# A change to a kernel

A Trainium2 kernel in raw Bass. Each change is traced through the code before it is run; then its result is given, and at the end why.

## The inputs

From the reference program:

~~~python
kernel_name = 'mk_perceiver_d1_seqx_r2_49ff15'
~~~

The reference program's inputs, by name, type and shape:

~~~text
x: float32 [1, 512, 512]
ctx_768: float32 [1, 8192, 384]
L0_xattn_Wq: float32 [512, 1024]
L0_xattn_Wk: float32 [384, 1024]
L0_xattn_Wv: float32 [384, 1024]
L0_xattn_Wo: float32 [1024, 512]
L0_xattn_bo: float32 [512]
L0_attn_Wq: float32 [512, 512]
L0_attn_Wk: float32 [512, 512]
L0_attn_Wv: float32 [512, 512]
L0_attn_Wo: float32 [512, 512]
L0_ffn_router_w: float32 [512, 8]
L0_ffn_w_in: float32 [8, 512, 512]
L0_ffn_b_in: float32 [8, 512]
L0_ffn_w_out: float32 [8, 512, 512]
L0_ffn_b_out: float32 [8, 512]
~~~

## The kernel

This version passes the check below. Parts that the changes do not touch are left out, as marked.

~~~python
import math
from contextlib import ExitStack
import concourse.bass as bass
import numpy as np
from concourse import mybir
F32 = mybir.dt.float32
F16 = mybir.dt.float16
ALU = mybir.AluOpType
ACT = mybir.ActivationFunctionType
X_AXIS = mybir.AxisListType.X
P = 128
D = 512
T = 512
QT = T // P
DT = D // P
EPS = 1e-5
NKEY = 8192
CTX = 384
CT = CTX // P
HX = 16
DH = 64
PAIRS = HX // 2
CHUNK = 2048
NCHUNK = NKEY // CHUNK
KB = CHUNK // P
DUOS = KB // 2
STEPS = 2 * DUOS
KT = CHUNK // 512
VW = 2 * DH + 1
CTX_SCALE = 16.0
W_SCALE = 256.0
KV_SCALE = 16.0
Q_SCALE = 16.0
P_SCALE = 256.0
M_UNIT = 64.0
KV_EVAC = KV_SCALE / (CTX_SCALE * W_SCALE)
EXP_SCALE = 1.0 / (Q_SCALE * KV_SCALE * math.sqrt(DH))
HS = 16
DS = D // HS
E = 8
H = 512
RING = 4
HEAD = 4
PSTEPS = NCHUNK * STEPS
KV_KEYS = 256
KV_JOBS = CHUNK // KV_KEYS
LAG = 2
def job_plan():
# ... lines 49 to 59 left out
    steps[STEPS - 1].append((("R", 0), False))
    steps[2].append((("R", 1), True))
    for s in steps:
        s.sort(key=lambda j: not j[1])
        kv = [j for j in s if j[0][0] in "KV"]
        rest = [j for j in s if j[0][0] not in "KV"]
        s[:] = rest[:1] + kv + rest[1:]
    return steps
PLAN = job_plan()
JOBS = sum(map(len, PLAN))
EARLY = [job for step in PLAN for job, late in step if not late]
LATE = JOBS - len(EARLY)
NUMBER = {job: n for n, (job, late) in enumerate(j for step in PLAN for j in step)}
FIRST_NUMBER = {job: LATE + n for n, job in enumerate(EARLY)}
LAST_NUMBER = {job: n for n, job in enumerate(j for step in PLAN for j, late in step if late)}
KV_ORDER = {job: n for n, job in enumerate(j for j in EARLY if j[0] in "KV")}
LAST_MAX = [("M", h, QT - 1, KT - 1) for h in range(2)]
WK_STEP = STEPS - 2
assert JOBS % 2 == 0
def one_of(n):
    return slice(n, n + 1) if isinstance(n, int) else bass.ds(n, 1)
def layer_norm_rows(nc, dve, x, xn, stats, mv, rs, ln_step, root):
# ... lines 82 to 88 left out
    dve.wait_ge(ln_step, 2)
    nc.vector.tensor_scalar(rs[:, 0, :], mv[:, :, 1], EPS, None, ALU.add).then_inc(ln_step, 1)
    dve.wait_ge(root, 1)
    nc.vector.reciprocal(rs[:, 2, :], rs[:, 1, :]).then_inc(ln_step, 1)
    dve.wait_ge(ln_step, 4)
    nc.vector.tensor_tensor(rs[:, 3, :], rs[:, 2, :], rs[:, 2, :], ALU.mult).then_inc(ln_step, 1)
    dve.wait_ge(ln_step, 5)
    nc.vector.tensor_tensor(rs[:, 4, :], rs[:, 3, :], rs[:, 0, :], ALU.mult).then_inc(ln_step, 1)
    dve.wait_ge(ln_step, 6)
    nc.vector.tensor_scalar(rs[:, 5, :], rs[:, 4, :], -0.5, 1.5, ALU.mult, ALU.add).then_inc(ln_step, 1)
    dve.wait_ge(ln_step, 7)
    nc.vector.tensor_tensor(rs[:, 6, :], rs[:, 5, :], rs[:, 2, :], ALU.mult).then_inc(ln_step, 1)
    dve.wait_ge(ln_step, 8)
    for t in range(QT):
# ... lines 103 to 105 left out
LN_VAR = 3
LN_DONE = 9
def prologue(nc, a, dram, keep):
    with ExitStack() as ctx:
        sb = lambda name, shape, dt=F32: ctx.enter_context(nc.sbuf_tensor(name, shape, dt))
        sem = lambda name: ctx.enter_context(nc.semaphore(name))
        PIECE = 512
        NPIECE = NKEY // PIECE
# ... lines 114 to 122 left out
        ps = [ctx.enter_context(nc.psum_tensor(f"pp{i}", [P, 512], F32)) for i in range(4)]
# ... lines 124 to 131 left out
        with nc.Block() as block:
            @block.sync
            def _(sp):
                sp.dma_start(x[:], a["x"][0].rearrange("(t p) d -> p t d", p=P)).then_inc(x_loaded, 16)
                sp.dma_start(wq[:], a["L0_xattn_Wq"].rearrange("(k p) n -> p k n", p=P)).then_inc(wq_loaded, 16)
                for n in range(NPIECE):
                    if n >= 2:
                        sp.wait_ge(ctx_lo, n - 1)
                    sp.dma_start(raw[:, n % 2], a["ctxT"].rearrange("(k p) n -> p k n", p=P)[
                        :, :, n * PIECE:(n + 1) * PIECE]).then_inc(raw_loaded[n % 2], 16)
            @block.gpsimd
            def _(pool):
                nc.gpsimd.memset(keep.ident[:], 0.0).then_inc(ident_set, 1)
                nc.gpsimd.memset(keep.ident16[:], 0.0).then_inc(ident_set, 1)
                pool.wait_ge(ident_set, 2)
                for m in (keep.ident, keep.ident16):
                    nc.gpsimd.affine_select(out=m[:], in_=m[:], compare_op=ALU.not_equal, fill=1.0, base=0,
                                            pattern=[[-1, P]], channel_multiplier=1).then_inc(ident_set, 1)
            @block.scalar
            def _(act):
                act.wait_ge(ln_step, LN_VAR)
                nc.scalar.activation(rs[:, 1, :], rs[:, 0, :], ACT.Sqrt).then_inc(root, 1)
                for n in range(NPIECE):
                    act.wait_ge(raw_loaded[n % 2], 16 * (n // 2 + 1))
                    nc.scalar.activation(keep.ctx[:, 0, :, n * PIECE:(n + 1) * PIECE], raw[:, n % 2], ACT.Copy,
                                         scale=CTX_SCALE).then_inc(ctx_hi, 1)
                for n in range(PAIRS):
                    act.wait_ge(q_ready, n + 1)
                    if n >= 2:
                        act.wait_ge(q_stored[n % 2], 16 * (n // 2))
                    nc.scalar.activation(qout[:, n % 2, :], ps[n % 4][:], ACT.Copy).then_inc(q_out, 1)
                    act.wait_ge(q_out, n + 1)
                    act.dma_start(dram.q[n], qout[:, n % 2, :]).then_inc(q_stored[n % 2], 16)
                for s in q_stored:
                    act.wait_ge(s, 16 * PAIRS // 2)
            @block.vector
            def _(dve):
                dve.wait_ge(x_loaded, 16)
                layer_norm_rows(nc, dve, x, xn, stats, mv, rs, ln_step, root)
                for t in range(DT):
                    dve.wait_ge(turned, t + 1)
                    nc.vector.tensor_copy(xnT[:, t, :], ps[t][:]).then_inc(turned_out, 1)
                for n in range(NPIECE):
                    dve.wait_ge(ctx_hi, n + 1)
                    nc.vector.scalar_tensor_tensor(
                        out=keep.ctx[:, 1, :, n * PIECE:(n + 1) * PIECE], in0=raw[:, n % 2], scalar=CTX_SCALE,
                        in1=keep.ctx[:, 0, :, n * PIECE:(n + 1) * PIECE], op0=ALU.mult,
                        op1=ALU.subtract).then_inc(ctx_lo, 1)
            @block.tensor
            def _(pe):
                pe.wait_ge(ident_set, 4)
                pe.wait_ge(ln_step, LN_DONE)
                for d in range(DT):
                    for t in range(QT):
                        i = nc.tensor.transpose(ps[d][:, t * P:(t + 1) * P], xn[:, t, d * P:(d + 1) * P],
                                                keep.ident[:])
                    i.then_inc(turned, 1)
                pe.wait_ge(wq_loaded, 16)
                pe.wait_ge(turned_out, DT)
                for n in range(PAIRS):
                    if n >= 4:
                        pe.wait_ge(q_out, n - 3)
                    for k in range(DT):
                        i = nc.tensor.matmul(ps[n % 4][:], wq[:, k, n * P:(n + 1) * P], xnT[:, k, :],
                                             start=(k == 0), stop=(k == DT - 1))
                    i.then_inc(q_ready, 1)
def cross_attention(nc, a, dram, keep):
    with ExitStack() as ctx:
        sb = lambda name, shape, dt=F32: ctx.enter_context(nc.sbuf_tensor(name, shape, dt))
        sem = lambda name: ctx.enter_context(nc.semaphore(name))
        C = keep.ctx
        SA = sb("sa", [P, 2, 2, CHUNK], F16)
        SB = sb("sb", [P, 2, 2, CHUNK], F16)
        VT = sb("vt", [P, 2, KB, 2, VW], F16)
        QA = sb("qa", [P, 2, 2, T], F16)
        MB = sb("mb", [P, 2, 2, T], F16)
# ... lines 208 to 210 left out
        p32 = sb("p32", [P, 2, 1024])
        ph = sb("ph", [P, RING, 1024], F16)
        pl = sb("pl", [P, RING, 1024], F16)
# ... lines 214 to 219 left out
        md = sb("md", [P, 2, QT])
        corr = sb("corr", [P, 2, 2, QT])
        ln_p = sb("ln_p", [P, 1])
        spair = [ctx.enter_context(nc.psum_tensor(f"scores{i}", [P, 2, 512], F32)) for i in range(2)]
        work = [ctx.enter_context(nc.psum_tensor(f"work{i}", [P, 512], F32)) for i in range(2)]
        O = ctx.enter_context(nc.psum_tensor("pv", [P, 2, 512], F32))
        O_view = O[:, :, 0:2 * VW].rearrange("p b (t n) -> p b t n", n=VW)
        scores_ready, exp_done, ph_ready = sem("scores_ready"), sem("exp_done"), sem("ph_ready")
        pl_ready, av_done, o_free = sem("pl_ready"), sem("av_done"), sem("o_free")
        job_filled, job_free, out_stored = sem("job_filled"), sem("job_free"), sem("out_stored")
        hi_ready, corr_ready = sem("hi_ready"), sem("corr_ready")
        cm_ready, m_ready, md_ready = sem("cm_ready"), sem("m_ready"), sem("md_ready")
        w_loaded, w_hi, w_split = sem("w_loaded"), [sem("wk_hi"), sem("wv_hi")], [sem("wk_split"), sem("wv_split")]
        q_loaded, q_hi, q_set = sem("q_loaded"), sem("q_hi"), sem("q_set")
        o_part, out_rec, out_norm = sem("o_part"), sem("out_rec"), sem("out_norm")
        consts_set = sem("consts_set")
        def after(n):
            return n + 1 + HEAD
        def early(item, job):
            return item * JOBS + NUMBER[job]
        def where(p, s, last):
            c, d = divmod(s % PSTEPS, STEPS)
            pair = p + s // PSTEPS
            return pair, c, d, pair * NCHUNK + c, None if last and c == NCHUNK - 1 else (c + 1) % NCHUNK
        def corr_count(pair, c, h):
            return (pair * (NCHUNK - 1) + c - 1) * 2 + h + 1
        def jobs_of(p, s, last):
            pair, c, d, item, nxt = where(p, s, last)
            number = NUMBER if nxt is not None else LAST_NUMBER
            for job, late in PLAN[d]:
                if late or nxt is not None:
                    n = number[job]
                    of = (pair, item, c) if late else (pair + 1 if nxt == 0 else pair, item + 1, nxt)
                    yield ((item + 1) * JOBS + n, n % 2, job) + of
        def run_pairs(eng, step, finish):
            for s in range(LAG):
                step(0, s, False)
            with eng.Fori(0, PAIRS - 1) as p:
                for s in range(LAG, PSTEPS + LAG):
                    step(p, s, False)
            for s in range(LAG, PSTEPS):
                step(PAIRS - 1, s, True)
            finish()
        with nc.Block() as block:
            @block.sync
            def _(sp):
                def load_w(p):
                    for n, w in enumerate(("wk_pairs", "wv_pairs")):
                        sp.dma_start(w_raw[:, n].rearrange("p k n -> p (k n)"),
                                     a[w][one_of(p)].rearrange("a p n -> (a p) n")).then_inc(w_loaded, 16)
                def load_q(p):
                    sp.dma_start(q_raw[:], dram.q[one_of(p)].rearrange("a p n -> (a p) n")).then_inc(q_loaded, 16)
                def pair(p, last):
                    if not last:
                        for s in w_split:
                            sp.wait_ge(s, p + 1)
                        load_w(p + 1)
                        sp.wait_ge(q_set, 2 * p + 2)
                        load_q(p + 1)
                    sp.wait_ge(out_norm, p + 1)
                    sp.dma_start(dram.o[one_of(p)].rearrange("a p n -> (a p) n"),
                                 out[:].rearrange("p t h d -> p (t h d)")).then_inc(out_stored, 16)
                sp.sem_inc(out_stored, HEAD)
                load_w(0)
                load_q(0)
                with sp.Fori(0, PAIRS - 1) as p:
                    pair(p, False)
                pair(PAIRS - 1, True)
                sp.wait_ge(out_stored, 16 * PAIRS + HEAD)
            @block.gpsimd
            def _(pool):
                nc.gpsimd.memset(ln_p[:], math.log(P_SCALE)).then_inc(consts_set, 1)
                nc.gpsimd.memset(VT[:, :, :, :, DH:DH + 1], 1.0).then_inc(consts_set, 1)
                pool.wait_ge(consts_set, 2)
                nc.gpsimd.memset(SB[DH:DH + 1], M_UNIT).then_inc(consts_set, 1)
            @block.tensor
            def _(pe):
                def fill(n, bank, job, item, c, k_done):
                    W, par = work[bank], c % 2
                    pe.wait_ge(job_free, after(n - 2))
                    if job[0] == "K":
                        keys = slice(c * CHUNK + job[1] * KV_KEYS, c * CHUNK + (job[1] + 1) * KV_KEYS)
                        for k in range(CT):
                            for w, x in [(0, 0), (0, 1), (1, 0)]:
                                i = nc.tensor.matmul(W[:, 0:KV_KEYS], w_hl[:, 0, w, k, :], C[:, x, k, keys],
                                                     start=(k == 0 and (w, x) == (0, 0)),
                                                     stop=(k == CT - 1 and (w, x) == (1, 0)))
                    elif job[0] == "V":
                        for b in range(KV_KEYS // P):
                            k0 = c * CHUNK + job[1] * KV_KEYS + b * P
                            for k in range(CT):
                                for x, w in [(0, 0), (0, 1), (1, 0)]:
                                    i = nc.tensor.matmul(W[:, b * P:(b + 1) * P], C[:, x, k, k0:k0 + P],
                                                         w_hl[:, 1, w, k, :],
                                                         start=(k == 0 and (x, w) == (0, 0)),
                                                         stop=(k == CT - 1 and (x, w) == (1, 0)))
                    elif job[0] == "M":
                        _, h, q, kt = job
                        if h == 0:
                            pe.wait_ge(job_free, after(k_done(("K", 2 * kt + 1))))
                        i = nc.tensor.matmul(W[:], QA[:, par, h, q * P:(q + 1) * P],
                                             SA[:, par, h, kt * 512:(kt + 1) * 512], start=True, stop=True)
                    else:
                        h = job[1]
                        pe.wait_ge(m_ready, 2 * item + h + 1)
                        for q in range(QT):
                            i = nc.tensor.matmul(W[0:1, q * P:(q + 1) * P], m16[:, par, h, q:q + 1],
                                                 keep.ident16[:], start=True, stop=True)
                    i.then_inc(job_filled, 1)
                def scores(item, c, d, b, nxt):
                    g = item * STEPS + d
                    h, par = d // DUOS, c % 2
                    if b == 0:
                        if d == 0:
                            pe.wait_ge(job_free, after(early(item, ("R", 0))))
                        if d == DUOS:
                            late = NUMBER if nxt is not None else LAST_NUMBER
                            pe.wait_ge(job_free, after((item + 1) * JOBS + late[("R", 1)]))
                        pe.wait_ge(exp_done, after(g - 2))
                    kb = (d % DUOS) * 2 + b
                    nc.tensor.matmul(spair[d % 2][:, b, :], SA[:, par, h, kb * P:(kb + 1) * P],
                                     QA[:, par, h, :], start=True, stop=False)
                    i = nc.tensor.matmul(spair[d % 2][:, b, :], SB[0:DH + 1, par, h, kb * P:(kb + 1) * P],
                                         MB[0:DH + 1, par, h, :], start=False, stop=True)
                    if b == 1:
                        i.then_inc(scores_ready, 1)
                def weigh(item, c, d, b):
                    g = item * STEPS + d
                    h, par, at = d // DUOS, c % 2, d % RING
                    if b == 0:
                        if d % DUOS == 0:
                            pe.wait_ge(o_free, after(2 * item + h - 1))
                        pe.wait_ge(pl_ready, after(g))
                    kb = (d % DUOS) * 2 + b
                    for q in range(QT):
                        o = (q % 2) * VW
                        cols = slice(b * T + q * P, b * T + (q + 1) * P)
                        nc.tensor.matmul(O[:, q // 2, o:o + VW], ph[:, at, cols], VT[:, par, kb, h, :],
                                         start=(kb == 0 and q % 2 == 0), stop=False, skip_group_check=True)
                        i = nc.tensor.matmul(O[:, q // 2, o:o + DH + 1], pl[:, at, cols],
                                             VT[:, par, kb, h, 0:DH + 1], start=False,
                                             stop=(kb == KB - 1), skip_group_check=True)
                    if b == 1:
                        i.then_inc(av_done, 1)
                def step(p, s, last):
                    pair, c, d, item, nxt = where(p, s, last)
                    jobs = [(n, bank, job, it, ch, lambda k: (item + 1) * JOBS + NUMBER[k])
                            for n, bank, job, _, it, ch in jobs_of(p, s, last)]
                    if nxt == 0:
                        if d < 3 and d % 2 == 0:
                            pe.wait_ge(w_split[d // 2], pair + 2)
                    if nxt is not None and nxt < 2 and d == 2:
                        pe.wait_ge(q_set, 2 * pair + (3 if nxt == 0 else 2))
                    scores(item, c, d, 0, nxt)
                    for j in jobs[0:1]:
                        fill(*j)
                    scores(item, c, d, 1, nxt)
                    for j in jobs[1:2]:
                        fill(*j)
                    lagging = None
                    if s >= LAG:
                        _, c2, d2, item2, _ = where(p, s - LAG, last)
                        weigh(item2, c2, d2, 0)
                    for j in jobs[2:3]:
                        fill(*j)
                    if s >= LAG:
                        weigh(item2, c2, d2, 1)
                    for j in jobs[3:]:
                        fill(*j)
                def finish():
                    for d in range(STEPS - LAG, STEPS):
                        for b in range(2):
                            weigh(PAIRS * NCHUNK - 1, NCHUNK - 1, d, b)
                for s, n in ((scores_ready, 0), (av_done, 0), (job_filled, LATE)):
                    pe.sem_inc(s, HEAD + n)
                pe.wait_ge(consts_set, 3)
                for s in w_split:
                    pe.wait_ge(s, 1)
                pe.wait_ge(q_set, 1)
                for job in EARLY:
                    n = FIRST_NUMBER[job]
                    fill(n, n % 2, job, 0, 0, FIRST_NUMBER.__getitem__)
                run_pairs(pe, step, finish)
            @block.scalar
            def _(act):
                def w_high(n, p, job_number=None):
                    act.wait_ge(w_loaded, 32 * p + 32)
                    if job_number is not None:
                        act.wait_ge(job_filled, after(job_number))
                    nc.scalar.activation(w_hl[:, n, 0], w_raw[:, n], ACT.Copy, scale=W_SCALE).then_inc(w_hi[n], 1)
                def q_high(p, par):
                    act.wait_ge(q_loaded, 16 * p + 16)
                    for h in range(2):
                        for rows in (slice(0, DH), slice(DH, P)):
                            i = nc.scalar.activation(QA[rows, par, h, :], q_raw[h * DH:(h + 1) * DH, :], ACT.Copy,
                                                     scale=Q_SCALE)
                    i.then_inc(q_hi, 1)
                def drain(n, bank, job, pair, item, c):
                    W, par = work[bank], c % 2
                    if job[0] == "K":
                        keys = slice(job[1] * KV_KEYS, (job[1] + 1) * KV_KEYS)
                        act.wait_ge(job_filled, after(n))
                        nc.scalar.activation(SA[0:DH, par, 0, keys], W[0:DH, 0:KV_KEYS], ACT.Copy, scale=KV_EVAC)
                        nc.scalar.activation(SB[0:DH, par, 0, keys], W[0:DH, 0:KV_KEYS], ACT.Copy,
                                             scale=KV_EVAC).then_inc(hi_ready, 1)
                        nc.scalar.activation(SB[0:DH, par, 1, keys], W[DH:P, 0:KV_KEYS], ACT.Copy, scale=KV_EVAC)
                        nc.scalar.activation(SA[DH:P, par, 1, keys], W[DH:P, 0:KV_KEYS], ACT.Copy,
                                             scale=KV_EVAC).then_inc(hi_ready, 1)
                    elif job[0] == "V":
                        act.wait_ge(job_filled, after(n))
                        v = VT[:, par, job[1] * 2:(job[1] + 1) * 2].rearrange("p k h n -> p (k h) n")
                        nc.scalar.activation(v[:, :, 0:DH], W[:, 0:KV_KEYS].rearrange("p (k n) -> p k n", n=DH),
                                             ACT.Copy, scale=KV_EVAC).then_inc(hi_ready, 2)
                    elif job[0] == "R" and c > 0:
                        h = job[1]
                        act.wait_ge(md_ready, corr_count(pair, c, h))
                        nc.scalar.activation(corr[:, par, h, :], md[:, h, :], ACT.Exp,
                                             scale=M_UNIT * EXP_SCALE).then_inc(corr_ready, 1)
                def step(p, s, last):
                    pair, c, d, item, nxt = where(p, s, last)
                    g = item * STEPS + d
                    act.wait_ge(scores_ready, after(g))
                    act.wait_ge(pl_ready, after(g - 2))
                    nc.scalar.activation(p32[:, d % 2, :], spair[d % 2][:].rearrange("p b n -> p (b n)"), ACT.Exp,
                                         bias=ln_p[:], scale=EXP_SCALE).then_inc(exp_done, 1)
                    if nxt is not None and nxt < 2 and d == 0:
                        act.wait_ge(scores_ready, after(item * STEPS - 1))
                        q_high(pair + 1 if nxt == 0 else pair, nxt)
                    if nxt == 0 and d == 0:
                        w_high(1, pair + 1, early(item, ("V", KV_JOBS - 1)))
                    for j in jobs_of(p, s, last):
                        drain(*j)
                    if nxt == NCHUNK - 1 and d == WK_STEP and not last:
                        w_high(0, pair + 1, early(item + 1, ("K", KV_JOBS - 1)))
                    act.wait_ge(av_done, after(g - RING))
                    act.wait_ge(exp_done, after(g))
                    nc.scalar.activation(ph[:, d % RING, :], p32[:, d % 2, :], ACT.Copy).then_inc(ph_ready, 1)
                for s in (exp_done, ph_ready):
                    act.sem_inc(s, HEAD)
                act.wait_ge(consts_set, 3)
                w_high(0, 0)
                w_high(1, 0)
                q_high(0, 0)
                for job in EARLY:
                    n = FIRST_NUMBER[job]
                    drain(n, n % 2, job, 0, 0, 0)
                run_pairs(act, step, lambda: None)
            @block.vector
            def _(dve):
                def w_low(n, p):
                    dve.wait_ge(w_hi[n], p + 1)
                    nc.vector.scalar_tensor_tensor(out=w_hl[:, n, 1], in0=w_raw[:, n], scalar=W_SCALE,
                                                   in1=w_hl[:, n, 0], op0=ALU.mult,
                                                   op1=ALU.subtract).then_inc(w_split[n], 1)
                def q_low(n, par):
                    dve.wait_ge(q_hi, n)
# ... lines 476 to 480 left out
                def new_maximum(n, pair, item, c, h):
                    par = c % 2
                    dve.wait_ge(job_free, after(n))
                    nc.vector.tensor_reduce(cm[:, h, :], cmx[:, h], X_AXIS, ALU.max).then_inc(cm_ready, 1)
                    dve.wait_ge(cm_ready, 2 * item + h + 1)
                    if c == 0:
                        nc.vector.tensor_scalar(m16[:, par, h, :], cm[:, h, :], 1.0 / M_UNIT, None,
                                                ALU.mult).then_inc(m_ready, 1)
                        return
                    nc.vector.scalar_tensor_tensor(out=m16[:, par, h, :], in0=cm[:, h, :], scalar=1.0 / M_UNIT,
# ... lines 491 to 493 left out
                    nc.vector.tensor_tensor(md[:, h, :], m16[:, 1 - par, h, :], m16[:, par, h, :],
                                            ALU.subtract).then_inc(md_ready, 1)
                def drain(n, bank, job, pair, item, c):
                    W, par = work[bank], c % 2
                    if job[0] in "KV":
                        hi_count = (item * len(KV_ORDER) + KV_ORDER[job]) * 2
                    if job[0] == "K":
                        keys = slice(job[1] * KV_KEYS, (job[1] + 1) * KV_KEYS)
                        for h in range(2):
                            hi, lo = (slice(0, DH), slice(DH, P)) if h == 0 else (slice(DH, P), slice(0, DH))
                            dve.wait_ge(hi_ready, hi_count + h + 1)
                            i = nc.vector.scalar_tensor_tensor(
                                out=SA[lo, par, h, keys], in0=W[hi, 0:KV_KEYS], scalar=KV_EVAC,
                                in1=SA[hi, par, h, keys], op0=ALU.mult, op1=ALU.subtract)
                        i.then_inc(job_free, 1)
                    elif job[0] == "V":
                        dve.wait_ge(hi_ready, hi_count + 2)
                        v = VT[:, par, job[1] * 2:(job[1] + 1) * 2].rearrange("p k h n -> p (k h) n")
                        nc.vector.scalar_tensor_tensor(
                            out=v[:, :, DH + 1:VW], in0=W[:, 0:KV_KEYS].rearrange("p (k n) -> p k n", n=DH),
                            scalar=KV_EVAC, in1=v[:, :, 0:DH], op0=ALU.mult, op1=ALU.subtract).then_inc(job_free, 1)
                    elif job[0] == "M":
                        _, h, q, kt = job
                        dve.wait_ge(job_filled, after(n))
                        nc.vector.tensor_reduce(cmx[:, h, q, kt:kt + 1], W[:], X_AXIS, ALU.max).then_inc(job_free, 1)
                        if job == LAST_MAX[h]:
                            new_maximum(n, pair, item, c, h)
                    else:
                        h = job[1]
                        dve.wait_ge(job_filled, after(n))
                        nc.vector.tensor_scalar(MB[DH:DH + 1, par, h, :], W[0:1, :], -1.0, None,
                                                ALU.mult).then_inc(job_free, 1)
                def low(item, d):
                    g = item * STEPS + d
                    dve.wait_ge(ph_ready, after(g))
                    nc.vector.tensor_tensor(pl[:, d % RING, :], p32[:, d % 2, :], ph[:, d % RING, :],
                                            ALU.subtract).then_inc(pl_ready, 1)
                def gather(pair, item, c, h):
                    unit = 2 * item + h
                    par = c % 2
                    dve.wait_ge(av_done, after(unit * DUOS + DUOS - 1))
                    if c == 0:
                        for b in range(2):
# ... lines 537 to 550 left out
                def finish_pair(pair, item):
                    dve.wait_ge(o_free, after(2 * item + 1))
                    nc.vector.reciprocal(rec[:], acc[:, :, :, :, DH]).then_inc(out_rec, 1)
                    dve.wait_ge(out_rec, pair + 1)
                    dve.wait_ge(out_stored, 16 * pair + HEAD)
                    for h in range(2):
                        for q in range(QT):
# ... lines 558 to 560 left out
                    i.then_inc(out_norm, 1)
                def step(p, s, last):
                    pair, c, d, item, nxt = where(p, s, last)
                    if s >= 1:
                        _, _, d1, item1, _ = where(p, s - 1, last)
                        low(item1, d1)
                    if nxt is not None and nxt < 2 and d == 0:
                        q_low(2 * pair + (3 if nxt == 0 else 2), nxt)
                    if nxt == 0 and d == 0:
                        w_low(1, pair + 1)
                    for j in jobs_of(p, s, last):
                        drain(*j)
                    if nxt == NCHUNK - 1 and d == WK_STEP and not last:
                        w_low(0, pair + 1)
                    if d == DUOS + LAG - 1:
                        gather(pair, item, c, 0)
                    if d == LAG - 1 and s >= STEPS:
                        pair0, c0, _, item0, _ = where(p, s - STEPS, last)
                        gather(pair0, item0, c0, 1)
                        if c0 == NCHUNK - 1:
                            finish_pair(pair0, item0)
# ... lines 582 to 590 left out
                q_low(1, 0)
                for job in EARLY:
                    n = FIRST_NUMBER[job]
                    drain(n, n % 2, job, 0, 0, 0)
                run_pairs(dve, step, finish)
def rope_constants():
    inv = (np.float32(1.0) / np.float32(10000.0) ** (np.arange(0, DS, 2, dtype=np.float32) / np.float32(DS)))
# ... lines 598 to 606 left out
    tile4 = lambda t: np.ascontiguousarray(np.tile(t, (P // DS, 1)).astype(np.float32))
    return tile4(np.cos(angle)), tile4(np.sin(angle)), turn
def self_attention(nc, a, dram, keep, x):
    with ExitStack() as ctx:
        sb = lambda name, shape, dt=F32: ctx.enter_context(nc.sbuf_tensor(name, shape, dt))
        sem = lambda name: ctx.enter_context(nc.semaphore(name))
# ... lines 613 to 630 left out
        bank = [ctx.enter_context(nc.psum_tensor(f"bank{i}", [P, 512], F32)) for i in range(8)]
# ... lines 632 to 643 left out
        S_AT = {3: (0, 0), 2: (1, 0), 0: (1, 384), 1: (2, 0)}
        T_AT = {0: (3, 0), 1: (4, 0), 3: (4, 384), 2: (5, 0)}
        with nc.Block() as block:
            @block.sync
            def _(sp):
                for t in range(QT):
                    sp.dma_start(o_all[:, :, t, :], dram.o.rearrange("a p (t n) -> p a t n", t=QT)[:, :, t, :]
                                 ).then_inc(loaded["o"], 16)
                sp.dma_start(wo_x[:], a["L0_xattn_Wo"].rearrange("(k p) n -> p k n", p=P)).then_inc(loaded["wo_x"], 16)
                sp.dma_start(x[:], a["x"][0].rearrange("(t p) d -> p t d", p=P)).then_inc(loaded["x"], 16)
                sp.dma_start(bo[:], a["L0_xattn_bo"].rearrange("(o n) -> o n", o=1).broadcast_to([P, D])
                             ).then_inc(loaded["bo"], 16)
                for n in ("Wq", "Wk", "Wv", "Wo"):
                    sp.dma_start(w_at[n][:], a[f"attn_{n}T"].rearrange("(k p) n -> p k n", p=P)).then_inc(loaded[n], 16)
                for t, n in ((cos, "rope_cos"), (sin, "rope_sin"), (turn, "rope_turn"), (causal, "causal")):
                    sp.dma_start(t[:], a[n]).then_inc(loaded["rope"], 16)
# ... lines 660 to 746 left out
            def _(act):
                act.wait_ge(ln_step, LN_VAR)
                nc.scalar.activation(rs[:, 1, :], rs[:, 0, :], ACT.Sqrt).then_inc(root, 1)
                for n in range(2 * DT):
                    act.wait_ge(proj, n + 1)
                    nc.scalar.activation(qk[:, n, :], bank[4 + n % 4][:], ACT.Copy).then_inc(proj_out, 1)
                for t in range(QT):
                    act.wait_ge(v_ready, t + 1)
                    nc.scalar.activation(v[:, t, :], bank[4 + t][:], ACT.Copy).then_inc(v_out, 1)
                def exps(n):
                    act.wait_ge(s_bias, n + 1)
                    if n >= 2:
                        act.wait_ge(p_turned, n - 1)
                    for t in range(QT):
                        b, o = S_AT[t]
                        i = nc.scalar.activation(pr[:, n % 2, t, 0:(t + 1) * P], bank[b][:, o:o + (t + 1) * P], ACT.Exp,
                                                 bias=nb[:, n, t:t + 1], scale=1.0 / math.sqrt(DS),
                                                 accum_out=rsum[:, n, t:t + 1])
                    i.then_inc(s_exp, 1)
                exps(0)
                for n in range(HS):
                    if n + 1 < HS:
                        exps(n + 1)
                    act.wait_ge(p_turned, n + 1)
                    for k in range(QT):
                        b, o = T_AT[k]
                        i = nc.scalar.activation(pT[:, n % 2, k, k * P:T], bank[b][:, o:o + (QT - k) * P], ACT.Copy)
                    i.then_inc(p_turned_out, 1)
                    if n % 4 == 3:
                        act.wait_ge(av_ready, n // 4 + 1)
                        nc.scalar.activation(oT[:, n // 4, :], bank[6 + n // 4 % 2][:], ACT.Copy).then_inc(av_out, 1)
# ... lines 778 to 836 left out
def experts(nc, a, keep, out, x):
    with ExitStack() as ctx:
        sb = lambda name, shape, dt=F32: ctx.enter_context(nc.sbuf_tensor(name, shape, dt))
        sem = lambda name: ctx.enter_context(nc.semaphore(name))
        HT = H // P
# ... lines 842 to 855 left out
        up = [ctx.enter_context(nc.psum_tensor(f"up{i}", [P, 512], F32)) for i in range(4)]
        down = [ctx.enter_context(nc.psum_tensor(f"down{i}", [P, 512], F32)) for i in range(4)]
# ... lines 858 to 868 left out
            def _(sp):
                def load(e, b, wait):
                    if wait:
                        sp.wait_ge(up_ready, HT * (e - 1))
                    sp.dma_start(w_in[:, b], a["L0_ffn_w_in"][one_of(e)].rearrange("e (k p) n -> p (e k) n", p=P)
                                 ).then_inc(in_loaded[b], 16)
                    if wait:
                        sp.wait_ge(down_ready, QT * (e - 1))
                    sp.dma_start(w_out[:, b], a["L0_ffn_w_out"][one_of(e)].rearrange("e (k p) n -> p (e k) n", p=P)
                                 ).then_inc(out_loaded[b], 16)
                for t, s in ((router, a["L0_ffn_router_w"].rearrange("(k p) n -> p k n", p=P)),
                             (b_in, a["b_in_columns"]), (b_out, a["L0_ffn_b_out"])):
                    sp.dma_start(t[:], s).then_inc(small_loaded, 16)
                load(0, 0, False)
                load(1, 1, False)
                with sp.Fori(1, E // 2) as e2:
                    load(e2 * 2, 0, True)
                    load(e2 * 2 + 1, 1, True)
                sp.wait_ge(down_out, QT * (E + 1))
                sp.dma_start(out[0].rearrange("(t p) d -> p t d", p=P), x[:]).then_inc(stored, 16)
                sp.wait_ge(stored, 16)
# ... lines 890 to 944 left out
            def _(act):
                act.wait_ge(ln_step, LN_VAR)
                nc.scalar.activation(rs[:, 1, :], rs[:, 0, :], ACT.Sqrt).then_inc(root, 1)
                act.wait_ge(lg_step, 3)
                for t in range(QT):
                    i = nc.scalar.activation(probs[:, t, :], logits[:, t, :], ACT.Exp, bias=lneg[:, t:t + 1], scale=1.0,
                                             accum_out=lsum[:, t:t + 1])
                i.then_inc(lg_exp, 1)
                def gelu(e, b, first):
                    for m in range(HT):
                        act.wait_ge(up_ready, HT * e + m + 1)
                        if not first:
                            act.wait_ge(down_ready, QT * (e - 1))
                        nc.scalar.activation(hT[:, b, m, :], up[m][:], ACT.Gelu_apprx_tanh,
                                             bias=b_in[:, e * HT + m:e * HT + m + 1] if isinstance(e, int)
                                             else b_in[:, bass.ds(e * HT + m, 1)]).then_inc(up_out, 1)
                act.wait_ge(small_loaded, 48)
                gelu(0, 0, True)
                gelu(1, 1, True)
                with act.Fori(1, E // 2) as e2:
                    gelu(e2 * 2, 0, False)
                    gelu(e2 * 2 + 1, 1, False)
# ... lines 967 to 1012 left out
def build(nc, a, out):
    dram, keep = Kept(), Kept()
    dram.q = nc.dram_tensor("q_by_pair", (PAIRS, P, T), F32).ap()
    dram.o = nc.dram_tensor("o_by_pair", (PAIRS, P, QT * P), F32).ap()
    with ExitStack() as ctx:
        keep.ident = ctx.enter_context(nc.sbuf_tensor("ident", [P, P], F32))
        keep.ident16 = ctx.enter_context(nc.sbuf_tensor("ident16", [P, P], F16))
        with nc.sbuf_tensor("ctx_halves", [P, 2, CT, NKEY], F16) as keep.ctx:
            prologue(nc, a, dram, keep)
            cross_attention(nc, a, dram, keep)
        with nc.sbuf_tensor("x", [P, QT, D], F32) as x:
            self_attention(nc, a, dram, keep, x)
            experts(nc, a, keep, out, x)
def kernel(**inputs):
# ... lines 1027 to 1044 left out
    a = {n: nc.dram_tensor(f"in_{n}", v.shape, mybir.dt.from_np(v.dtype), kind="ExternalInput").ap()
         for n, v in arrays.items()}
    out = nc.dram_tensor("out_0", (1, T, D), F32, kind="ExternalOutput").ap()
# ... lines 1048 to 1051 left out
~~~

## The check

Each version is built for the chip and then run in the instruction-level simulator with its race detector on. The run must end, and the outputs must be finite and agree with the reference within bounds. A version can fail by a data race, a semaphore race, a deadlock, NaN or inf, wrong values, a read of memory that it has not written, or a refusal by the build. The simulator fills memory that was never written with NaN and refuses most reads of bytes that still belong to an earlier tile.

## Change 1, to the kernel above

~~~diff
--- before.py
+++ after.py
@@ -60,22 +60,22 @@
     steps[STEPS - 1].append((("R", 0), False))
     steps[2].append((("R", 1), True))
     for s in steps:
-        s.sort(key=lambda j: not j[1])
-        kv = [j for j in s if j[0][0] in "KV"]
-        rest = [j for j in s if j[0][0] not in "KV"]
-        s[:] = rest[:1] + kv + rest[1:]
+        s.sort(key=lambda j: j[0][0] not in "KV")
     return steps
 PLAN = job_plan()
-JOBS = sum(map(len, PLAN))
+BANKS = 3
+JOBS = sum(map(len, PLAN)) + 1
 EARLY = [job for step in PLAN for job, late in step if not late]
-LATE = JOBS - len(EARLY)
+LATE = sum(late for step in PLAN for _, late in step)
 NUMBER = {job: n for n, (job, late) in enumerate(j for step in PLAN for j in step)}
 FIRST_NUMBER = {job: LATE + n for n, job in enumerate(EARLY)}
 LAST_NUMBER = {job: n for n, job in enumerate(j for step in PLAN for j, late in step if late)}
 KV_ORDER = {job: n for n, job in enumerate(j for j in EARLY if j[0] in "KV")}
 LAST_MAX = [("M", h, QT - 1, KT - 1) for h in range(2)]
 WK_STEP = STEPS - 2
-assert JOBS % 2 == 0
+assert JOBS % BANKS == 0 and EARLY[-1] == ("R", 0)
+RING_S = 3
+POOL_COLS = 256
 def one_of(n):
     return slice(n, n + 1) if isinstance(n, int) else bass.ds(n, 1)
 def layer_norm_rows(nc, dve, x, xn, stats, mv, rs, ln_step, root):
@@ -220,12 +220,14 @@
         md = sb("md", [P, 2, QT])
         corr = sb("corr", [P, 2, 2, QT])
         ln_p = sb("ln_p", [P, 1])
-        spair = [ctx.enter_context(nc.psum_tensor(f"scores{i}", [P, 2, 512], F32)) for i in range(2)]
-        work = [ctx.enter_context(nc.psum_tensor(f"work{i}", [P, 512], F32)) for i in range(2)]
+        ones = sb("ones", [P, 1], F16)
+        scored = [ctx.enter_context(nc.psum_tensor(f"scores{i}", [P, 512], F32)) for i in range(RING_S)]
+        work = [ctx.enter_context(nc.psum_tensor(f"work{i}", [P, 512], F32)) for i in range(BANKS)]
         O = ctx.enter_context(nc.psum_tensor("pv", [P, 2, 512], F32))
         O_view = O[:, :, 0:2 * VW].rearrange("p b (t n) -> p b t n", n=VW)
         scores_ready, exp_done, ph_ready = sem("scores_ready"), sem("exp_done"), sem("ph_ready")
         pl_ready, av_done, o_free = sem("pl_ready"), sem("av_done"), sem("o_free")
+        pl_pool, copied = sem("pl_pool"), sem("copied")
         job_filled, job_free, out_stored = sem("job_filled"), sem("job_free"), sem("out_stored")
         hi_ready, corr_ready = sem("hi_ready"), sem("corr_ready")
         cm_ready, m_ready, md_ready = sem("cm_ready"), sem("m_ready"), sem("md_ready")
@@ -235,6 +237,11 @@
         consts_set = sem("consts_set")
         def after(n):
             return n + 1 + HEAD
+        def count_of(job):
+            return 2 if job == ("R", 0) else 1
+        def score_bank(i):
+            k = i % (2 * PSTEPS)
+            return scored[k % RING_S], RING_S if k >= 2 * PSTEPS % RING_S else 2 * PSTEPS % RING_S
         def early(item, job):
             return item * JOBS + NUMBER[job]
         def where(p, s, last):
@@ -250,7 +257,7 @@
                 if late or nxt is not None:
                     n = number[job]
                     of = (pair, item, c) if late else (pair + 1 if nxt == 0 else pair, item + 1, nxt)
-                    yield ((item + 1) * JOBS + n, n % 2, job) + of
+                    yield ((item + 1) * JOBS + n, n % BANKS, job) + of
         def run_pairs(eng, step, finish):
             for s in range(LAG):
                 step(0, s, False)
@@ -289,14 +296,52 @@
             @block.gpsimd
             def _(pool):
                 nc.gpsimd.memset(ln_p[:], math.log(P_SCALE)).then_inc(consts_set, 1)
+                nc.gpsimd.memset(ones[:], 1.0).then_inc(consts_set, 1)
                 nc.gpsimd.memset(VT[:, :, :, :, DH:DH + 1], 1.0).then_inc(consts_set, 1)
-                pool.wait_ge(consts_set, 2)
+                pool.wait_ge(consts_set, 3)
                 nc.gpsimd.memset(SB[DH:DH + 1], M_UNIT).then_inc(consts_set, 1)
+                def low(item, c, d):
+                    g = item * STEPS + d
+                    cols = slice(2 * T - POOL_COLS, 2 * T)
+                    pool.wait_ge(ph_ready, after(g))
+                    pool.wait_ge(pl_pool, after(g - 1))
+                    pool.wait_ge(copied, copies(item, c, d))
+                    nc.gpsimd.tensor_tensor(pl[:, d % RING, cols], p32[:, d % 2, cols], ph[:, d % RING, cols],
+                                            ALU.subtract).then_inc(pl_pool, 1)
+                def copies(item, c, d):
+                    k_jobs = sum(job[0] == "K" for step in PLAN[:d + 1] for job, _ in step)
+                    ahead = 0 if c is None else k_jobs
+                    return 2 * (KV_JOBS * (item + 1) + ahead)
+                def copy(n, bank, job, pair, item, c, low_done=None):
+                    if job[0] == "K":
+                        if low_done is not None:
+                            pool.wait_ge(pl_pool, after(low_done))
+                        par, keys = c % 2, slice(job[1] * KV_KEYS, (job[1] + 1) * KV_KEYS)
+                        for h in range(2):
+                            pool.wait_ge(hi_ready, (item * len(KV_ORDER) + KV_ORDER[job]) * 2 + h + 1)
+                            rows = slice(h * DH, (h + 1) * DH)
+                            before = (item * KV_JOBS + job[1]) * 2 + h
+                            if job[1] + h > 0 or low_done is not None:
+                                pool.wait_ge(copied, before)
+                            nc.gpsimd.tensor_tensor(SB[0:DH, par, h, keys], SA[rows, par, h, keys],
+                                                    ones[rows, :].to_broadcast([DH, KV_KEYS]),
+                                                    ALU.mult).then_inc(copied, 1)
+                def step(p, s, last):
+                    _, _, d, item, _ = where(p, s, last)
+                    if s >= 1:
+                        _, _, d1, item1, nxt1 = where(p, s - 1, last)
+                        low(item1, nxt1, d1)
+                    for j in jobs_of(p, s, last):
+                        copy(*j, low_done=item * STEPS + d - 1)
+                pool.sem_inc(pl_pool, HEAD)
+                for job in EARLY:
+                    copy(0, 0, job, 0, 0, 0)
+                run_pairs(pool, step, lambda: low(PAIRS * NCHUNK - 1, None, STEPS - 1))
             @block.tensor
             def _(pe):
                 def fill(n, bank, job, item, c, k_done):
                     W, par = work[bank], c % 2
-                    pe.wait_ge(job_free, after(n - 2))
+                    pe.wait_ge(job_free, after(n - BANKS))
                     if job[0] == "K":
                         keys = slice(c * CHUNK + job[1] * KV_KEYS, c * CHUNK + (job[1] + 1) * KV_KEYS)
                         for k in range(CT):
@@ -325,24 +370,25 @@
                         for q in range(QT):
                             i = nc.tensor.matmul(W[0:1, q * P:(q + 1) * P], m16[:, par, h, q:q + 1],
                                                  keep.ident16[:], start=True, stop=True)
-                    i.then_inc(job_filled, 1)
+                    i.then_inc(job_filled, count_of(job))
                 def scores(item, c, d, b, nxt):
-                    g = item * STEPS + d
+                    n = 2 * (item * STEPS + d) + b
+                    bank, ago = score_bank(2 * (c * STEPS + d) + b)
                     h, par = d // DUOS, c % 2
                     if b == 0:
                         if d == 0:
-                            pe.wait_ge(job_free, after(early(item, ("R", 0))))
+                            pe.wait_ge(job_free, after(early(item, ("R", 0)) + 1))
+                            pe.wait_ge(copied, (item + 1) * 2 * KV_JOBS)
                         if d == DUOS:
                             late = NUMBER if nxt is not None else LAST_NUMBER
                             pe.wait_ge(job_free, after((item + 1) * JOBS + late[("R", 1)]))
-                        pe.wait_ge(exp_done, after(g - 2))
+                    pe.wait_ge(exp_done, after(n - ago))
                     kb = (d % DUOS) * 2 + b
-                    nc.tensor.matmul(spair[d % 2][:, b, :], SA[:, par, h, kb * P:(kb + 1) * P],
+                    nc.tensor.matmul(bank[:], SA[:, par, h, kb * P:(kb + 1) * P],
                                      QA[:, par, h, :], start=True, stop=False)
-                    i = nc.tensor.matmul(spair[d % 2][:, b, :], SB[0:DH + 1, par, h, kb * P:(kb + 1) * P],
+                    i = nc.tensor.matmul(bank[:], SB[0:DH + 1, par, h, kb * P:(kb + 1) * P],
                                          MB[0:DH + 1, par, h, :], start=False, stop=True)
-                    if b == 1:
-                        i.then_inc(scores_ready, 1)
+                    i.then_inc(scores_ready, 1)
                 def weigh(item, c, d, b):
                     g = item * STEPS + d
                     h, par, at = d // DUOS, c % 2, d % RING
@@ -350,6 +396,8 @@
                         if d % DUOS == 0:
                             pe.wait_ge(o_free, after(2 * item + h - 1))
                         pe.wait_ge(pl_ready, after(g))
+                    if b == 1:
+                        pe.wait_ge(pl_pool, after(g))
                     kb = (d % DUOS) * 2 + b
                     for q in range(QT):
                         o = (q % 2) * VW
@@ -392,13 +440,13 @@
                             weigh(PAIRS * NCHUNK - 1, NCHUNK - 1, d, b)
                 for s, n in ((scores_ready, 0), (av_done, 0), (job_filled, LATE)):
                     pe.sem_inc(s, HEAD + n)
-                pe.wait_ge(consts_set, 3)
+                pe.wait_ge(consts_set, 4)
                 for s in w_split:
                     pe.wait_ge(s, 1)
                 pe.wait_ge(q_set, 1)
                 for job in EARLY:
                     n = FIRST_NUMBER[job]
-                    fill(n, n % 2, job, 0, 0, FIRST_NUMBER.__getitem__)
+                    fill(n, n % BANKS, job, 0, 0, FIRST_NUMBER.__getitem__)
                 run_pairs(pe, step, finish)
             @block.scalar
             def _(act):
@@ -419,12 +467,10 @@
                     if job[0] == "K":
                         keys = slice(job[1] * KV_KEYS, (job[1] + 1) * KV_KEYS)
                         act.wait_ge(job_filled, after(n))
-                        nc.scalar.activation(SA[0:DH, par, 0, keys], W[0:DH, 0:KV_KEYS], ACT.Copy, scale=KV_EVAC)
-                        nc.scalar.activation(SB[0:DH, par, 0, keys], W[0:DH, 0:KV_KEYS], ACT.Copy,
-                                             scale=KV_EVAC).then_inc(hi_ready, 1)
-                        nc.scalar.activation(SB[0:DH, par, 1, keys], W[DH:P, 0:KV_KEYS], ACT.Copy, scale=KV_EVAC)
-                        nc.scalar.activation(SA[DH:P, par, 1, keys], W[DH:P, 0:KV_KEYS], ACT.Copy,
-                                             scale=KV_EVAC).then_inc(hi_ready, 1)
+                        for h in range(2):
+                            rows = slice(h * DH, (h + 1) * DH)
+                            nc.scalar.activation(SA[rows, par, h, keys], W[rows, 0:KV_KEYS], ACT.Copy,
+                                                 scale=KV_EVAC).then_inc(hi_ready, 1)
                     elif job[0] == "V":
                         act.wait_ge(job_filled, after(n))
                         v = VT[:, par, job[1] * 2:(job[1] + 1) * 2].rearrange("p k h n -> p (k h) n")
@@ -435,34 +481,44 @@
                         act.wait_ge(md_ready, corr_count(pair, c, h))
                         nc.scalar.activation(corr[:, par, h, :], md[:, h, :], ACT.Exp,
                                              scale=M_UNIT * EXP_SCALE).then_inc(corr_ready, 1)
+                def exp(item, c, d, b):
+                    g = item * STEPS + d
+                    bank, _ = score_bank(2 * (c * STEPS + d) + b)
+                    act.wait_ge(scores_ready, after(2 * g + b))
+                    if b == 0:
+                        act.wait_ge(pl_ready, after(g - 2))
+                        act.wait_ge(pl_pool, after(g - 2))
+                    nc.scalar.activation(p32[:, d % 2, b * T:(b + 1) * T], bank[:], ACT.Exp,
+                                         bias=ln_p[:], scale=EXP_SCALE).then_inc(exp_done, 1)
                 def step(p, s, last):
                     pair, c, d, item, nxt = where(p, s, last)
                     g = item * STEPS + d
-                    act.wait_ge(scores_ready, after(g))
-                    act.wait_ge(pl_ready, after(g - 2))
-                    nc.scalar.activation(p32[:, d % 2, :], spair[d % 2][:].rearrange("p b n -> p (b n)"), ACT.Exp,
-                                         bias=ln_p[:], scale=EXP_SCALE).then_inc(exp_done, 1)
+                    jobs = list(jobs_of(p, s, last))
+                    exp(item, c, d, 0)
+                    for j in jobs[:1]:
+                        drain(*j)
+                    exp(item, c, d, 1)
                     if nxt is not None and nxt < 2 and d == 0:
-                        act.wait_ge(scores_ready, after(item * STEPS - 1))
+                        act.wait_ge(scores_ready, after(2 * item * STEPS - 1))
                         q_high(pair + 1 if nxt == 0 else pair, nxt)
                     if nxt == 0 and d == 0:
                         w_high(1, pair + 1, early(item, ("V", KV_JOBS - 1)))
-                    for j in jobs_of(p, s, last):
+                    for j in jobs[1:]:
                         drain(*j)
                     if nxt == NCHUNK - 1 and d == WK_STEP and not last:
                         w_high(0, pair + 1, early(item + 1, ("K", KV_JOBS - 1)))
                     act.wait_ge(av_done, after(g - RING))
-                    act.wait_ge(exp_done, after(g))
+                    act.wait_ge(exp_done, after(2 * g + 1))
                     nc.scalar.activation(ph[:, d % RING, :], p32[:, d % 2, :], ACT.Copy).then_inc(ph_ready, 1)
                 for s in (exp_done, ph_ready):
                     act.sem_inc(s, HEAD)
-                act.wait_ge(consts_set, 3)
+                act.wait_ge(consts_set, 4)
                 w_high(0, 0)
                 w_high(1, 0)
                 q_high(0, 0)
                 for job in EARLY:
                     n = FIRST_NUMBER[job]
-                    drain(n, n % 2, job, 0, 0, 0)
+                    drain(n, n % BANKS, job, 0, 0, 0)
                 run_pairs(act, step, lambda: None)
             @block.vector
             def _(dve):
@@ -522,11 +578,12 @@
                         h = job[1]
                         dve.wait_ge(job_filled, after(n))
                         nc.vector.tensor_scalar(MB[DH:DH + 1, par, h, :], W[0:1, :], -1.0, None,
-                                                ALU.mult).then_inc(job_free, 1)
+                                                ALU.mult).then_inc(job_free, count_of(job))
                 def low(item, d):
                     g = item * STEPS + d
                     dve.wait_ge(ph_ready, after(g))
-                    nc.vector.tensor_tensor(pl[:, d % RING, :], p32[:, d % 2, :], ph[:, d % RING, :],
+                    cols = slice(0, 2 * T - POOL_COLS)
+                    nc.vector.tensor_tensor(pl[:, d % RING, cols], p32[:, d % 2, cols], ph[:, d % RING, cols],
                                             ALU.subtract).then_inc(pl_ready, 1)
                 def gather(pair, item, c, h):
                     unit = 2 * item + h
@@ -591,7 +648,7 @@
                 q_low(1, 0)
                 for job in EARLY:
                     n = FIRST_NUMBER[job]
-                    drain(n, n % 2, job, 0, 0, 0)
+                    drain(n, n % BANKS, job, 0, 0, 0)
                 run_pairs(dve, step, finish)
 def rope_constants():
     inv = (np.float32(1.0) / np.float32(10000.0) ** (np.arange(0, DS, 2, dtype=np.float32) / np.float32(DS)))
~~~

### Trace

1. Hunks in order.
 - Plan and constants: K/V jobs sort first. BANKS=3, JOBS gains 1, LATE is recounted, asserts change, and RING_S=3 and POOL_COLS=256 appear.
 - Allocation: `ones`, three one-bank `scored`, three `work`, semaphores `pl_pool` and `copied`. Helpers `count_of` and `score_bank`.
 - `jobs_of`: bank is n % 3.
 - Pool: a memset of `ones`, waits moved to 3, plus `low`, `copies`, `copy` and a step loop.
 - PE: job_free distance 3, double increment for R0, per-half scores, a `copied` wait, a `pl_pool` wait in `weigh`, consts 4.
 - ACT: SB writes removed, per-half `exp`, first job drained between halves, doubled counts.
 - DVE: R0 adds 2, `low` narrows to columns 0:768, bank n % 3.

2. Job numbering. Most of `job_plan` is left out. KT=4, QT=4, KV_JOBS=8 suggest 8+8+32+2=50 jobs; the old assert wanted an even number and the new one wants 51 % 3 == 0, which agrees. LATE equals the old 50 − len(EARLY), so `sem_inc(job_filled, HEAD+LATE)` is unchanged. The DVE initial increments are in left-out lines and name at most the same LATE.

3. Does the skipped number 50 break a wait? R0 is appended to the last step after the left-out placement, is not K/V, and so ends as number 49. Its fill and drain add 2, giving 51 per item. First trip: early jobs run LATE..49, then job_filled is 4+51. Next item, number 0 (bank 0) waits for −3, number 48 (bank 0). Number 1 waits for 49 (bank 1). Number 2 waits for 50, met by the same +2, and bank 2 was last used by 47, older still. The d==0 score wait, `early(item, R0) + 1`, gives item·51+51+HEAD, exactly the total. On the last item, LAST_NUMBER gives dense numbers from 0 on bank n % 3, and JOBS % 3 = 0 keeps banks aligned.

4. Reordered jobs. An h=0 M waits for its K(2kt+1) in job_free. K now comes earlier in a step than before, never later than an M of that step, so PE cannot wait on a job it has yet to fill. R1 is appended after the left-out placement and the sort is stable, so it stays behind the M jobs of step 2. KV_ORDER is built from the same PLAN, and ACT, DVE and Pool all walk that order, so hi_ready counts agree.

5. Score banks. STEPS=16, PSTEPS=64, 128 halves per pair, 128 % 3 = 2. k=0 uses bank 0, last used by k=126: two ago. k=1 uses bank 1, last used by 127: two ago. k=2 uses bank 2, last used by 125: three ago. `RING_S if k >= 2` gives 2, 2, 3. A middle k=64 follows 61: three. At n=0, after(−2)=3, below the initial 4. Both PE and ACT compute the index from c and d within the pair, so they name the same bank. PSUM adds to 3+3+2=8 banks, full but not over.

6. Doubled counts. scores_ready: ACT waits after(2g+b), and PE increments once per half. `after(2*item*STEPS - 1)` is the last half of the previous item, so QA of the other parity is free. The ph copy waits exp_done after(2g+1), both halves. No printed exp_done or scores_ready wait remains in old units.

7. p32 and pl. Pool `low` writes columns 768:1024 and DVE 0:768, which are disjoint and complete. Pool waits ph_ready after(g), which follows ACT's av_done after(g−4), closing reuse of the pl slot. `exp` at b==0 waits both pl_ready and pl_pool after(g−2) before p32 is overwritten. `weigh` b=0 reads columns 0:512 under pl_ready. b=1 reads 512:1024 and adds `pe.wait_ge(pl_pool, after(g))`.

8. SB copy. ACT writes SA[rows] and adds 1 to hi_ready per h; Pool waits (item·16 jobs + order)·2+h+1, the same increment DVE uses. DVE writes the opposite half of partitions, so it does not touch what Pool reads. Could Pool overwrite SB while PE reads the older item of that parity? Its hi_ready follows job_filled of a fill issued after scores of item−1, and matmuls complete in order. Could ACT overwrite SA before Pool reads it? Item+2's K fills follow scores(item+1, d=0), which waits copied ≥ (item+2)·16. Closed by that line.

9. Copied values. First item: 8 jobs × 2 = 16, and scores wait (0+1)·16. `before` = (item·8+j)·2+h equals the number of earlier copies. `low` for (item, d) runs at the start of step d+1, when the copies through step d are issued; `copies` asks 2·(8(item+1)+k_jobs), the same number. With nxt None, ahead is 0; the finish call passes None and d=15 and asks 2·8·32=512, the final total. low_done at g=0 is −1, so the wait is 4, supplied by `pool.sem_inc(pl_pool, HEAD)`. Peel and Fori join: the loop ends after low of s=64, d=0 of the next pair, and the last loop starts at s=2 with low of d=1. None is skipped or doubled.

10. Operand rules. Pool reads only SBUF: SA fp16, `ones` fp16, p32 fp32, ph fp16. For h=1 both inputs start at partition 64 and the output at 0. The Trainium skill's GPSIMD page says each core serves its own 16 partitions for ordinary elementwise work but prints no refusal of differing input and output starts; this remains a small doubt. Multiplying by 1.0 in fp32 and rounding back to fp16 returns the old SB value.

11. Constants. `ones` is set before `pool.wait_ge(consts_set, 3)`, so copies read it written. PE and ACT wait 4, so ln_p, VT's column and SB's row 64 are all set. Any DVE wait on consts_set is left out; at 3 it would still cover VT. `ones` costs two bytes plus padding; the printed large buffers with ctx come to about 180 KB of 208 KiB.

12. PSUM overlap on K drains: after hi_ready h=0, DVE reads W[0:64] while ACT reads W[64:128]. Those are different quadrants, which the skill's PSUM page measured as clean. DVE's h=1 read waits for the second increment.

13. Cycles. ACT step g now drains job 0 between halves. PE fills it after scores b=0, needing job n−3, which DVE drained in the previous step or earlier. PE's b=1 scores need at most half 2g−1, from ACT's step g−1. For w_high(1) at d=0, PE asks w_split[1] only at d=2, and DVE waits for ACT, whose first drain needs only PE. R0 or R1 as a first job needs DVE's maximum from an earlier step. Pool low(g) needs copies of steps ≤ g, whose hi_ready precedes ACT's exp(g+2), which waits pl_pool(g). No ring closes. At d=9, gather follows drains that need fills issued without o_free; it progresses.

14. Weighing: no fault is met in printed lines. The riskiest new access is Pool's write of SB read by the scores matmul, closed by `pe.wait_ge(copied, (item + 1) * 2 * KV_JOBS)`. What doubt remains lies in the partition shift on Pool and the hidden plan. The forecast is a pass.

Verdict before the run: it passes the check (chance of passing: 85 in 100).

### Result

The version passed the check.

## Why change 1 passed

A near version failed with a data race:

~~~text
PsumBankConflict: PSUM bank conflict (core 0): Activation READ(work0) and the earlier PE WRITE(work0) both use PSUM bank 3, partitions 0-31, and nothing orders them: the earlier instruction is PE instruction #315 and engine Activation is only synchronized with PE instructions through #298.
Prior Instruction I-1606 :  PE Matmult out=[dt.float32@work0_set:[[512, 128], [1, 256]]] in=[dt.float16@ctx_halves_set+26880:[[49152, 128], [1, 256]], dt.float16@w_hl_set:[[1536, 128], [1, 128]]] start_tensor_calc=False stop_tensor_calc=False tile_size=(128, 128) tile_position=(0, 0) 
[cut]
~~~

From that version to this one (the hunks that bear on the fault; 2 others are left out):

~~~diff
--- before.py
+++ after.py
@@ -67,5 +67,5 @@
 JOBS = sum(map(len, PLAN)) + 1
 EARLY = [job for step in PLAN for job, late in step if not late]
-LATE = JOBS - len(EARLY)
+LATE = sum(late for step in PLAN for _, late in step)
 NUMBER = {job: n for n, (job, late) in enumerate(j for step in PLAN for j in step)}
 FIRST_NUMBER = {job: LATE + n for n, job in enumerate(EARLY)}
~~~

The easiest place to break was the padded job count. `JOBS` is now 51 for 50 real jobs, the gap closed by `count_of` adding 2 for ("R", 0). The line that keeps it right is `LATE = sum(late for step in PLAN for _, late in step)`. With L late jobs, `pe.sem_inc(s, HEAD + n)` gives 4+L, the 50−L early jobs add 50−L, and the doubled one adds 1: 55, which is `after(50)`. The first job of the next item waits for `after(51)`, 56, so it must really be filled.

The near version had `LATE = JOBS - len(EARLY)`, L+1. Its start leaves job_filled at 56, so each later ACT wait can pass one fill early. The message shows this: an Activation read of work0 against a PE write ordered only through #298 of #315. Offset 26880 is 24576+2304, the second half of ctx at key 2304: K job 1 of chunk 1, the kind of job ACT drains one count early. That rule is from the code. The bank rule is stated by both the message and the PSUM page. The Pool waits also differ, but the message does not involve Pool; no run separates them. That the left-out DVE start uses LATE too is likely.

On a chip. No chip run of this version is shown, and a pass in the simulator leaves that open.

The trace in hindsight. The forecast was right. Steps 2 and 3 decided it: LATE stays the true late count, and the first total is 4+51, as recounted. Step 5 is false at "k=2 uses bank 2, last used by 125: three ago": the next pair's k=2 is half 130, and 130−125 is 5. The code waits for half 127, which is stricter, so nothing breaks. The result settles, for the checker only, step 10's doubt about differing start partitions on Pool. Steps 2, 4 and 9 leaned on the left-out `job_plan` for the number and order of jobs, and steps 2 and 11 met DVE start lines that are not printed.

To carry over. When a job count is padded so that numbers divide evenly over the banks, recount every constant derived from it, above all the semaphore's starting increment, and check that the total on the semaphore that counts fills, after the start, is exactly one below the count that the next item's first wait for a fill asks for.
